# A change to a kernel

A Trainium2 kernel in raw Bass. Each change is traced through the code before it is run; then its result is given, and at the end why.

## The inputs

From the reference program:

~~~python
kernel_name = 'mk_xattn_seq_d1_seqx_r4_4a12cb'
~~~

The reference program's inputs, by name, type and shape:

~~~text
x: float32 [4, 512, 320]
ctx_2048: float32 [4, 512, 512]
fside_Bx4x4_0: float32 [4, 4, 4]
L0_xattn_w_q: float32 [320, 320]
L0_xattn_w_k: float32 [512, 320]
L0_xattn_w_v: float32 [512, 320]
L0_xattn_w_k_ip: float32 [512, 320]
L0_xattn_w_v_ip: float32 [512, 320]
L0_xattn_w_out: float32 [320, 320]
L0_xattn_b_out: float32 [320]
~~~

## The kernel

This version passes the check below. Parts that the changes do not touch are left out, as marked.

~~~python
import concourse.bass as bass
from concourse import mybir
from contextlib import ExitStack
def cross_attention_kernel(
    nc: bass.Bass,
    x: bass.AP,
    x_t: bass.AP,
    ctx_t: bass.AP,
    ctx_ip_t: bass.AP,
    bbox: bass.AP,
    w_q: bass.AP,
    w_k: bass.AP,
    w_v: bass.AP,
    w_k_ip: bass.AP,
    w_v_ip: bass.AP,
    w_out: bass.AP,
    b_out: bass.AP,
    grid: bass.AP,
    eye: bass.AP,
    out: bass.AP,
):
    fp32 = mybir.dt.float32
    bf16 = mybir.dt.bfloat16
    ALU = mybir.AluOpType
    ACT = mybir.ActivationFunctionType
    AX = mybir.AxisListType
    B, S, D = x.shape
    C = ctx_t.shape[1]
    H, DH, NIP = 20, D // 20, 8
    T = ctx_t.shape[2] - NIP
    NEG = -10000.0
    GH = 4
    NG = H // GH
    NT = 4
    QT, KT = S // NT, T // NT
    HT = 128 // DH
    NC = C // 128
    TILES = [(t, min(128, D - 128 * t)) for t in range((D + 127) // 128)]
    ND = len(TILES)
    PAIRS = [(0, 0), (1, 0), (2, 0), (0, 1), (1, 1), (0, 2), (1, 2)]
    SR = DH * len(PAIRS)
    STEPS, SLOTS = NG * NT, GH
    UNITS = STEPS * SLOTS
    LEAD = 6
    WIDE = STEPS - LEAD + 1
    SCALE = float(DH) ** -0.5
    PLAN = {
# ... lines 48 to 53 left out
    FIRST = {21: ("ips_first", 0), 36: ("vip", 0)}
    ENDING = {69: ("den", NG - 2), 70: ("num", NG - 2)}
    PIECES = {"q": ND, "k": NC, "qk": NC, "v": NC, "f": ND, "vip": NC}
    NEXT = ("q", "k", "qk", "v")
    LAST = ("pt", "oip", "f")
    BEFORE_MX = [("q", 0), ("k", 0), ("q", 1), ("k", 1), ("qk", 2), ("kip", 0)]
    PROLOGUE = BEFORE_MX + [("v", i) for i in range(NT - 1)] + [("mt", 0), ("v", NT - 1)]
    WARM_UP = 4
    EPILOGUE = [("pt", 0), ("pt", 1)] + [("oip", i) for i in range(ND)]
    PROJ = [("q", 0), ("k", 0), ("q", 1), ("k", 1), ("qk", 2)]
    NP = len(PROJ)
    def plan(has_last, has_next):
        def kept(task):
            if task[0] in NEXT or task in (("mt", 0), ("ips", 0)):
                return has_next
            return has_last or task[0] not in LAST
# ... lines 70 to 79 left out
    def by_piece(has_last, has_next):
        return {at + c: (task, c) for at, task in plan(has_last, has_next).items()
                for c in range(PIECES.get(task[0], 1))}
    def by_end(has_last, has_next):
        return {at + PIECES.get(task[0], 1) - 1: task for at, task in plan(has_last, has_next).items()}
    def batch_of(task, b):
        if task[0] in NEXT or task in (("mt", 0), ("ips", 0)):
            return b + 1
        return b - 1 if task[0] in LAST else b
    class Turns:
        def __init__(self, tasks, half, odd):
            self.place = {task: n for n, task in enumerate(tasks)}
            self.half, self.odd, self.count = half, odd, len(tasks)
        def has(self, task):
            return task in self.place
        def bank(self, task):
            return (self.place[task] + self.odd) % 2
        def uses(self, task):
            return self.half + (self.place[task] + self.odd) // 2
        def done(self, task):
            return self.half * 2 + self.odd + self.place[task] + 1
    N0 = len(PROLOGUE)
    N1 = len(plan(False, True))
    NB = len(PLAN)
    assert NB % 2 == 0
    def turns(b, has_last, has_next):
        tasks = [plan(has_last, has_next)[at] for at in sorted(plan(has_last, has_next))]
        if not has_last:
            return Turns(tasks, N0 // 2, N0 % 2)
        return Turns(tasks, (N0 + N1) // 2 + (b - 1) * (NB // 2), (N0 + N1) % 2)
    PRO = Turns(PROLOGUE, 0, 0)
    before_end = N0 + N1 + (B - 2) * NB + len(plan(True, False))
    END = turns(B - 1, True, False)
    EPI = Turns(EPILOGUE, before_end // 2, before_end % 2)
    ctx = ExitStack()
    with ctx:
        def sb(name, shape, dt=fp32):
            return ctx.enter_context(nc.sbuf_tensor(name, shape, dt))
        def pb(name):
            return ctx.enter_context(nc.psum_tensor(name, [128, 512], fp32))
        def sem(name):
            return ctx.enter_context(nc.semaphore(name))
# ... lines 122 to 126 left out
        idf = sb("idf", [128, 128])
        idb = sb("idb", [128, 128], bf16)
        pick = sb("pick", [128, 2, GH * DH])
        xT = sb("xT", [128, ND, S])
        cT = sb("cT", [128, NC, T + NIP])
        parts = sb("parts", [128, NP, 3, S], bf16)
        resid = sb("resid", [128, 2, S])
        qst = sb("qst", [128, H, S], bf16)
        kst = sb("kst", [128, H, T], bf16)
        vst = sb("vst", [KT, NT, D])
        vaug = sb("vaug", [KT, NT, H, 2 * DH])
        mrow = sb("mrow", [128, GH * NT])
        mres = sb("mres", [128, GH * NT])
        mparts = sb("mparts", [128, 3 * GH * NT], bf16)
        mT = sb("mT", [3 * GH * NT, 128], bf16)
        P = sb("P", [KT, 2, GH, S])
        og = sb("og", [128, 2, S])
        num = sb("num", [128, ND, S])
        den = sb("den", [128, ND, S])
        denc = sb("denc", [128, 2, GH * S // 128])
        oT = sb("oT", [128, ND, S])
        xres = sb("xres", [128, NT, D])
        ob = sb("ob", [128, NT, D])
        tail_inv = sb("tail_inv", [128, S])
        tail_num = sb("tail_num", [128, S])
        cipT = sb("cipT", [128, NC, B * NIP])
        kipr = sb("kipr", [128, ND, B * NIP])
        kipp = sb("kipp", [128, 3, ND, B * NIP], bf16)
        kipst = sb("kipst", [SR, H, B * NIP], bf16)
        vips = sb("vips", [B * NIP, D])
        vblocks = sb("vblocks", [128, B, ND, 128])
        vb = sb("vb", [128, ND, 128])
        ips = sb("ips", [128, NT, H * NIP])
        ipp = sb("ipp", [128, NT, H * NIP])
        ipmax = sb("ipmax", [128, NT * H])
        ipden = sb("ipden", [128, NT * H])
        pT = sb("pT", [128, 2, S])
        boxes = sb("boxes", [128, B, 4, 4])
        gxy = sb("gxy", [128, NT, 2])
        cmp = sb("cmp", [128, 4, B * NT * 4])
        anyin = sb("anyin", [128, B * NT])
        mask = sb("mask", [128, B, NT, NIP])
        parts_d = nc.dram_tensor("parts_scratch", [NP, 3, 128, S], bf16, kind="Internal").ap()
        kip_d = nc.dram_tensor("kip_scratch", [3, D, B * NIP], bf16, kind="Internal").ap()
        vip_d = nc.dram_tensor("vip_scratch", [B * NIP, D], fp32, kind="Internal").ap()
        den_d = nc.dram_tensor("den_scratch", [NG, GH, S], fp32, kind="Internal").ap()
        og_d = nc.dram_tensor("og_scratch", [NG, GH, 2, DH, S], fp32, kind="Internal").ap()
        st_bank = [pb(f"st_bank{i}") for i in range(2)]
        mx_bank = [pb(f"mx_bank{i}") for i in range(2)]
        pv_bank = [pb(f"pv_bank{i}") for i in range(2)]
        work = [pb(f"work{i}") for i in range(2)]
        wide_bank = st_bank + mx_bank
        tail_bank = mx_bank + st_bank
        x_in, c_in, xres_in = sem("x_in"), sem("c_in"), sem("xres_in")
        wq_in, wk_in, wv_in, wo_in = sem("wq_in"), sem("wk_in"), sem("wv_in"), sem("wo_in")
        wip_in, eye_in, box_in, cip_in, bias_in = (sem("wip_in"), sem("eye_in"), sem("box_in"),
                                                   sem("cip_in"), sem("bias_in"))
        zeroed_v, zeroed_p, idb_made = sem("zeroed_v"), sem("zeroed_p"), sem("idb_made")
        work_done = sem("work_done")
        work_free = [sem(f"work_free{i}") for i in range(2)]
        first_part = sem("first_part")
        parts_made = sem("parts_made")
        second_part = sem("second_part")
        parts_out = [sem(f"parts_out{i}") for i in range(NP)]
        stacked = [sem(f"stacked{t}") for t in range(ND)]
        values_made = sem("values_made")
        mx_done, mx_read = sem("mx_done"), sem("mx_read")
        m_step, m_parts = sem("m_step"), sem("m_parts")
        m_rows = sem("m_rows")
        st_done, exp_done, pv_done = sem("st_done"), sem("exp_done"), sem("pv_done")
        og_made, og_out = sem("og_made"), sem("og_out")
        placed = [sem(f"placed{t}") for t in range(ND)]
        den_in, den_inv, den_out, normed = sem("den_in"), sem("den_inv"), sem("den_out"), sem("normed")
        kip_first, kip_step, kip_parts, kip_out, kip_in = (sem("kip_first"), sem("kip_step"),
                                                           sem("kip_parts"), sem("kip_out"), sem("kip_in"))
        vip_out, vblocks_in, vb_made = sem("vip_out"), sem("vblocks_in"), sem("vb_made")
        box_step, mask_made = sem("box_step"), sem("mask_made")
        ip_masked, ip_max, ip_shifted, ip_exp, ip_step, ip_inv, ip_probs = (
            sem("ip_masked"), sem("ip_max"), sem("ip_shifted"), sem("ip_exp"), sem("ip_step"),
            sem("ip_inv"), sem("ip_probs"))
        res_made, stored = sem("res_made"), sem("stored")
        pick_made = sem("pick_made")
        picked, tail_inverted, tail_normed, tail_made, tail_f, tail_ob = (
            sem("picked"), sem("tail_inverted"), sem("tail_normed"), sem("tail_made"),
                                                         sem("tail_f"), sem("tail_ob"))
        wip = sb("wip", [128, NC, D])
        block = ctx.enter_context(nc.Block())
        @block.sync
        def _(sp):
            def ready(v):
                if not isinstance(v, int):
                    sp.lower_val(v)
                return v
            def after_next(b):
                if isinstance(b, int):
                    return b + 2
                return (b + 2 - b // (B - 2)).with_bounds(min_val=3, max_val=B - 1)
            def load_x(b):
                for t, rows in TILES:
                    sp.dma_start(xT[0:rows, t, :], x_t[b, 128 * t:128 * t + rows]).then_inc(x_in, 16)
            def load_ctx(b):
                sp.dma_start(cT[:, :, :], ctx_t[b].rearrange("(c p) n -> p c n", p=128)).then_inc(c_in, 16)
            def store_parts(i, b):
                cut, read = ready(NP * b + i + 1), ready(16 * 2 * len(PAIRS) * b)
                sp.wait_ge(parts_made, cut)
                if not (isinstance(b, int) and b == 0):
                    sp.wait_ge(stacked[i // 2], read)
                sp.dma_start(parts_d[i].rearrange("i r s -> r i s"), parts[:, i]).then_inc(parts_out[i], 16)
            def fill_stack(kind, t, b, units_done):
                rows = TILES[t][1]
                tile, r = (2 * t + kind, 0) if rows == 128 else (NP - 1, kind * rows)
                stack, width = (qst, S) if kind == 0 else (kst, T)
                stored_parts = ready(16 * (b + 1))
                if units_done is not None:
                    units_done = ready(units_done)
                sp.wait_ge(parts_out[tile], stored_parts)
                if units_done is None:
                    sp.wait_ge(zeroed_p, 2)
                else:
                    sp.wait_ge(st_done, units_done)
                for slot, pair in enumerate(PAIRS):
                    sp.dma_start(
                        stack[slot * DH:(slot + 1) * DH, t * HT:t * HT + rows // DH, :],
                        parts_d[tile, pair[kind], r:r + rows, 0:width].rearrange("(h d) s -> d h s", d=DH),
                    ).then_inc(stacked[t], 16)
            def fill_stacks(t, b, units_done):
                fill_stack(0, t, b, units_done)
                fill_stack(1, t, b, units_done)
            def put_maxima(g, tn):
                which = ("mt", g)
                sp.wait_ge(work_free[tn.bank(which)], tn.uses(which) + 1)
                sp.dma_start(qst[SR:SR + 3, g * GH:(g + 1) * GH, :].rearrange("i h s -> i (h s)"),
                             mT[:, :]).then_inc(m_rows, 16)
            def store_group(b, g):
                n = NG * b + g
                sp.wait_ge(og_made, n + 1)
                sp.dma_start(og_d[g].rearrange("j c d s -> (j c d) s"), og[:, g % 2]).then_inc(og_out, 16)
            def place_output(b, g, tn=None):
                n = NG * b + g
                t, r = g // 2, (g % 2) * GH * DH
                read = ("oip", t)
                over = g % 2 == 0 and tn is not None and tn.has(read)
                stored_group, uses = ready(16 * (n + 1)), ready(tn.uses(read) + 1) if over else None
                sp.wait_ge(og_out, stored_group)
                if over:
                    sp.wait_ge(work_free[tn.bank(read)], uses)
                sp.dma_start(denc[:, g % 2, :], og_d[g, :, 1, 0].rearrange("j (r w) -> j r w", r=128 // GH)).then_inc(den_in, 16)
                sp.dma_start(num[r:r + GH * DH, t, :], og_d[g, :, 0]).then_inc(placed[t], 16)
            def spread_den(b, g):
                n = NG * b + g
                t, r = g // 2, (g % 2) * GH * DH
                sp.wait_ge(den_inv, n + 1)
                sp.dma_start(den_d[g].rearrange("j (r w) -> j r w", r=128 // GH), denc[:, g % 2, :]).then_inc(den_out, 16)
                sp.wait_ge(den_out, 16 * (n + 1))
                sp.dma_start(den[r:r + GH * DH, t, :],
                             den_d[g].unsqueeze(1).broadcast_to([GH, DH, S])).then_inc(placed[t], 16)
            def load_residual(b):
                if not (isinstance(b, int) and b == 0):
                    sp.wait_ge(stored, 16 * NT * b)
                sp.dma_start(xres[:, :, :], x[b].rearrange("(n p) d -> p n d", p=QT)).then_inc(xres_in, 16)
            def store_output(b, i, tn):
                sp.wait_ge(work_free[tn.bank(("f", i))], tn.uses(("f", i)) + 1)
                sp.dma_start(out[b, i * QT:(i + 1) * QT], ob[:, i]).then_inc(stored, 16)
            def stack_ip_keys():
                sp.wait_ge(kip_parts, 1)
                for t, rows in TILES:
                    sp.dma_start(kip_d[:, 128 * t:128 * t + rows].rearrange("i r m -> r i m"),
                                 kipp[0:rows, :, t]).then_inc(kip_out, 16)
                sp.wait_ge(kip_out, 16 * ND)
                for slot, pair in enumerate(PAIRS):
                    sp.dma_start(kipst[slot * DH:(slot + 1) * DH, :, :],
                                 kip_d[pair[1]].rearrange("(h d) m -> d h m", d=DH)).then_inc(kip_in, 16)
            def store_ip_values(tn):
                sp.wait_ge(work_free[tn.bank(("vip", 0))], tn.uses(("vip", 0)) + 1)
                sp.dma_start(vip_d, vips[:, :]).then_inc(vip_out, 16)
            def lay_blocks(heads):
                sp.wait_ge(vip_out, 16)
                sp.wait_ge(zeroed_p, 3)
                for h in heads:
                    t, r = h // HT, h % (2 * HT) * NIP
                    sp.dma_start(vblocks[r:r + NIP, :, t, h % HT * DH:(h % HT + 1) * DH],
                                 vip_d.rearrange("(b k) c -> k b c", k=NIP)[:, :, h * DH:(h + 1) * DH]).then_inc(vblocks_in, 16)
            BLOCKS_AT = (11, 12, 13, 15, 19)
            def iteration(b, has_last, has_next):
                tn = turns(b, has_last, has_next)
                for s in range(STEPS):
                    if s % 4 == 2 and tn.has(("mt", (s + 2) // 4 % NG)):
                        put_maxima((s + 2) // 4 % NG, tn)
                    if s == 0 and has_last:
                        store_group(b - 1, NG - 1)
                        place_output(b - 1, NG - 1)
                    if s == 2 and has_last:
                        spread_den(b - 1, NG - 1)
                        fill_stacks(2, b, UNITS * b)
                    if s > 5 and s % 4 == 1 and (has_next or s < 17):
                        spread_den(b, s // 4 - 2)
                    if s == 10 and not has_last:
                        store_ip_values(tn)
                    if s == 16 and not has_next:
                        spread_den(b, 2)
                    if s == 17 and has_next:
                        store_group(b, NG - 2)
                        fill_stack(1, 1, b + 1, UNITS * b + 64)
                    if s == 18 and has_next:
                        place_output(b, NG - 2, tn)
                        sp.wait_ge(work_done, tn.done(("v", NT - 1)))
                        load_ctx(after_next(b))
                    if s == 4 and has_next:
                        store_parts(0, b + 1)
                        store_parts(1, b + 1)
                    if s == (17 if has_next else 13) and has_last:
                        for i in range(NT - 1 if has_next else NT):
                            store_output(b - 1, i, tn)
                    if s == 8 and has_next:
                        fill_stacks(0, b + 1, UNITS * b + 32)
                        for i in range(2, NP):
                            store_parts(i, b + 1)
                    if s == 8 and has_next:
                        sp.wait_ge(work_done, tn.done(("qk", 2)))
                        load_x(after_next(b))
                    if s == 13 and not has_next:
                        store_group(b, 2)
                    if s in (6, 10, 14):
                        if s == 14 and not has_next:
                            load_residual(b)
                        else:
                            store_group(b, s // 4 - 1)
                        place_output(b, s // 4 - 1, tn)
                    if s == 16 and has_next:
                        fill_stack(0, 1, b + 1, UNITS * b + 64)
                    if s == STEPS - 1:
                        if has_last and has_next:
                            store_output(b - 1, NT - 1, tn)
                        if has_next:
                            spread_den(b, NG - 2)
                    if not has_last and s in BLOCKS_AT:
                        n = BLOCKS_AT.index(s) * GH
                        lay_blocks(range(n, n + GH))
                if has_next:
                    load_residual(b)
            sp.dma_start(wq[:, 0:2, :], w_q[0:256].rearrange("(t p) d -> p t d", p=128)).then_inc(wq_in, 16)
            sp.dma_start(wq[0:TILES[-1][1], ND - 1, :], w_q[256:D]).then_inc(wq_in, 16)
            load_x(0)
            load_ctx(0)
            sp.dma_start(cipT[:, :, :], ctx_ip_t.rearrange("(c p) m -> p c m", p=128)).then_inc(cip_in, 16)
            sp.dma_start(idf[:, :], eye).then_inc(eye_in, 16)
            store_parts(0, 0)
            store_parts(1, 0)
            fill_stacks(0, 0, None)
            for i in range(2, NP):
                store_parts(i, 0)
            fill_stacks(1, 0, None)
            put_maxima(0, PRO)
            sp.wait_ge(m_rows, 16)
            load_x(1)
            sp.wait_ge(work_done, PRO.done(("v", NT - 1)))
            load_ctx(1)
            fill_stacks(2, 0, None)
            stack_ip_keys()
            for t, rows in TILES:
                sp.dma_start(wo[0:rows, t, :], w_out[128 * t:128 * t + rows]).then_inc(wo_in, 16)
            sp.dma_start(bias[:, :], b_out.unsqueeze(0).broadcast_to([128, D])).then_inc(bias_in, 16)
            iteration(0, False, True)
            with sp.Fori(1, B - 1) as b:
                iteration(b, True, True)
            iteration(B - 1, True, False)
            for i in range(NT):
                sp.wait_ge(tail_ob, i + 1)
                sp.dma_start(out[B - 1, i * QT:(i + 1) * QT], ob[:, i]).then_inc(stored, 16)
            sp.wait_ge(stored, 16 * NT * B)
            for t in range(ND):
                sp.wait_ge(stacked[t], 16 * 2 * len(PAIRS) * B)
        @block.tensor
        def _(pe):
            def taken(tasks, which, tn):
                other = [t for t in tasks if tn.bank(t) != tn.bank(which)]
                if other:
                    last = max(other, key=lambda t: tn.place[t])
                    pe.wait_ge(work_free[tn.bank(last)], tn.uses(last) + 1)
            def piece(which, c, b, tn):
                kind, i = which
                bank = work[tn.bank(which)]
                uses = tn.uses(which)
                ends = c == PIECES.get(kind, 1) - 1
                if c == 0 and not (isinstance(uses, int) and uses == 0):
                    pe.wait_ge(work_free[tn.bank(which)], uses)
                if kind == "q":
                    if i == 0 and c == 0:
                        pe.wait_ge(x_in, 16 * ND * (b + 1))
                    last = nc.tensor.matmul(bank[:, :], wq[:, c, 128 * i:128 * (i + 1)],
                                            xT[:, c, :], start=(c == 0), stop=ends)
                elif kind == "k":
                    if i == 0 and c == 0:
                        pe.wait_ge(c_in, 16 * (b + 1))
                    last = nc.tensor.matmul(bank[:, :], wk[:, c, 128 * i:128 * (i + 1)],
                                            cT[:, c, :], start=(c == 0), stop=ends)
                elif kind == "qk":
                    if c < ND:
                        nc.tensor.matmul(bank[0:64, :], wq[:, c, 128 * i:D], xT[:, c, :],
                                         start=(c == 0), stop=(c == ND - 1))
                    last = nc.tensor.matmul(bank[64:128, :], wk[:, c, 128 * i:D], cT[:, c, :],
                                            start=(c == 0), stop=ends)
                elif kind == "v":
                    last = nc.tensor.matmul(bank[0:KT, 0:D], cT[:, c, i * KT:(i + 1) * KT], wv[:, c, :],
                                            start=(c == 0), stop=ends)
                elif kind == "mt":
                    pe.wait_ge(m_parts, NG * b + i + 1)
# ... lines 434 to 462 left out
                elif kind in ("den", "num"):
                    pe.wait_ge(og_made, NG * b + i + 1)
                    pe.wait_ge(pick_made, 1)
                    last = nc.tensor.matmul(bank[64:64 + GH * DH, :], pick[:, 1 if kind == "den" else 0, :],
                                            og[:, i % 2, :], start=True, stop=True)
                elif kind == "kip":
# ... lines 469 to 482 left out
            def task(which, b, tn):
                for c in range(PIECES.get(which[0], 1)):
                    piece(which, c, b, tn)
            def st(b, s, j, wide, first_wide):
# ... lines 487 to 495 left out
                elif not (isinstance(i, int) and i < 2):
                    pe.wait_ge(exp_done, i - 1)
                bank = wide_bank[j] if wide else st_bank[j % 2]
                nc.tensor.matmul(bank[0:KT, :], kst[:, h, kt * KT:(kt + 1) * KT], qst[:, h, :],
                                 start=True, stop=True).then_inc(st_done, 1)
            def mx(b, u, j):
                g, n = u // NT, u % NT
                h = g * GH + j
                i = UNITS * b + u * SLOTS + j
                if n == 0 and j == 0 and g % 2 == 0:
                    pe.wait_ge(stacked[g // 2], 16 * 2 * len(PAIRS) * (b + 1))
                if not (isinstance(i, int) and i < 2):
                    pe.wait_ge(mx_read, i - 1)
                nc.tensor.matmul(mx_bank[j % 2][:, 0:T], qst[0:SR, h, n * QT:(n + 1) * QT], kst[0:SR, h, :],
                                 start=True, stop=True).then_inc(mx_done, 1)
            def pv(b, s):
                g, kt = s // NT, s % NT
                if kt == 0:
                    pe.wait_ge(values_made, NG * b + g + 1)
                    earlier = NG * b + g - {0: 1, 1: 3}.get(g, 2)
                    if not (isinstance(earlier, int) and earlier < 0):
                        pe.wait_ge(og_made, earlier + 1)
                pe.wait_ge(exp_done, UNITS * b + (s + 1) * SLOTS)
                for j in range(GH):
                    last = nc.tensor.matmul(pv_bank[g % 2][32 * j:32 * (j + 1), :], vaug[:, kt, g * GH + j, :],
                                            P[:, s % 2, j, :], start=(kt == 0), stop=(kt == NT - 1))
                last.then_inc(pv_done, 1)
            def iteration(b, has_last, has_next):
                tn = turns(b, has_last, has_next)
                pieces = by_piece(has_last, has_next)
                for s in range(STEPS):
                    wide = not has_next and s >= WIDE
                    if not has_next and s == STEPS - 1:
                        for which in EPILOGUE[:2]:
                            task(which, b, EPI)
                    for j in range(SLOTS):
                        st(b, s, j, wide, wide and s == WIDE)
                        u = s + LEAD
                        if u < STEPS:
                            mx(b, u, j)
                        elif has_next:
                            mx(b + 1, u - STEPS, j)
                        if s * SLOTS + j in pieces:
                            which, c = pieces[s * SLOTS + j]
                            piece(which, c, batch_of(which, b), tn)
                        if j == (3 if wide else 1):
                            if s > 0:
                                pv(b, s - 1)
                            elif has_last:
                                pv(b - 1, STEPS - 1)
                if not has_next:
                    task(("oip", 0), b, EPI)
                    pv(b, STEPS - 1)
            pe.wait_ge(zeroed_v, 1)
            for _ in range(WARM_UP):
# ... lines 551 to 583 left out
            def tail_project(i, t):
                return nc.tensor.matmul(tail_bank[i][:, 0:D], oT[:, t, i * QT:(i + 1) * QT], wo[:, t, :],
                                        start=(t == 0), stop=(t == ND - 1))
# ... lines 587 to 595 left out
        def _(act):
            def copy_out(dst, src, which, tn):
                nc.scalar.activation(dst, src, ACT.Copy).then_inc(work_free[tn.bank(which)], 1)
# ... lines 599 to 633 left out
            def exp(b, s, j, wide):
                i = UNITS * b + s * SLOTS + j
                act.wait_ge(st_done, i + 1)
                step = STEPS * b + s
                if j == 0 and not (isinstance(step, int) and step < 2):
                    act.wait_ge(pv_done, step - 1)
                bank = wide_bank[j] if wide else st_bank[j % 2]
                nc.scalar.activation(P[:, s % 2, j, :], bank[0:KT, :], ACT.Exp,
                                     scale=SCALE).then_inc(exp_done, 1)
            def take_output(b, g):
                n = NG * b + g
                act.wait_ge(pv_done, NT * (n + 1))
                earlier = n - {0: 1, 1: 3}.get(g, 2)
                if not (isinstance(earlier, int) and earlier < 0):
                    act.wait_ge(og_out, 16 * (earlier + 1))
                nc.scalar.activation(og[:, g % 2, :], pv_bank[g % 2][:, :], ACT.Copy).then_inc(og_made, 1)
            def iteration(b, has_last, has_next):
                tn = turns(b, has_last, has_next)
                tasks = by_end(has_last, has_next)
                for s in range(STEPS):
                    wide = not has_next and s >= WIDE
                    for j in range(SLOTS):
                        exp(b, s, j, wide)
                        if s * SLOTS + j in tasks:
                            which = tasks[s * SLOTS + j]
                            task(which, batch_of(which, b), tn)
                        if j == (3 if wide else 2) and s % NT == 0:
                            if s > 0:
                                take_output(b, s // NT - 1)
                            elif has_last:
                                take_output(b - 1, NG - 1)
                        if (s, j) == ((17, 0) if has_next else (16, 0)):
                            act.wait_ge(ip_shifted, b + 1)
                            nc.scalar.activation(ipp[:, :, :], ipp[:, :, :], ACT.Exp).then_inc(ip_exp, 1)
                if not has_next:
                    take_output(b, NG - 1)
# ... lines 670 to 685 left out
        def _(dve):
            def task(which, b, tn):
# ... lines 688 to 692 left out
                if which in PROJ:
# ... lines 694 to 696 left out
                    if not (isinstance(n, int) and n < 2):
                        dve.wait_ge(parts_made, n if p == 0 else n - 1)
                    nc.vector.tensor_tensor(resid[:, p % 2, :], bank[:, :], parts[:, p, 0, :],
                                            ALU.subtract).then_inc(free, 1)
# ... lines 701 to 706 left out
                elif kind == "oip":
                    rows = TILES[i][1]
                    dve.wait_ge(work_done, tn.done(which))
                    dve.wait_ge(normed, ND * b + i + 1)
                    nc.vector.tensor_tensor(oT[0:rows, i, :], bank[0:rows, :], num[0:rows, i, :],
                                            ALU.add).then_inc(free, 1)
                elif kind == "f":
                    dve.wait_ge(work_done, tn.done(which))
                    if i == 0:
                        dve.wait_ge(res_made, b + 1)
                    nc.vector.tensor_tensor(ob[:, i, :], bank[:, 0:D], xres[:, i, :], ALU.add).then_inc(free, 1)
                elif kind == "pt":
                    dve.wait_ge(work_done, tn.done(which))
                    cols = min(128, H * NIP - 128 * i)
                    nc.vector.tensor_copy(pT[0:cols, i, :], bank[0:cols, :]).then_inc(free, 1)
                elif kind == "den":
                    dve.wait_ge(work_done, tn.done(which))
                    nc.vector.reciprocal(tail_inv[64:128, :], bank[64:128, :]).then_inc(free, 1)
                elif kind == "num":
                    dve.wait_ge(work_done, tn.done(which))
                    den_ = ("den", i)
                    dve.wait_ge(work_free[tn.bank(den_)], tn.uses(den_) + 1)
                    nc.vector.tensor_tensor(num[64:128, i // 2, :], bank[64:128, :], tail_inv[64:128, :],
                                            ALU.mult).then_inc(free, 1)
                elif kind == "kip":
                    w = B * NIP
                    dve.wait_ge(kip_first, ND)
                    for t, rows in TILES:
                        nc.vector.tensor_tensor(kipr[0:rows, t], bank[0:rows, t * w:(t + 1) * w],
                                                kipp[0:rows, 0, t], ALU.subtract).then_inc(kip_step, 1)
                    dve.wait_ge(kip_step, ND)
                    for t, rows in TILES:
                        nc.vector.tensor_copy(kipp[0:rows, 1, t], kipr[0:rows, t]).then_inc(kip_step, 1)
                    dve.wait_ge(kip_step, 2 * ND)
                    for t, rows in TILES:
                        last = nc.vector.tensor_tensor(kipp[0:rows, 2, t], kipr[0:rows, t], kipp[0:rows, 1, t], ALU.subtract)
                        if t < ND - 1:
                            last.then_inc(kip_step, 1)
                    last.then_inc(kip_parts, 1)
                    dve.wait_ge(kip_parts, 1)
                    nc.vector.memset(kipr[0:1, 0, 0:1], 0.0).then_inc(free, 1)
            def row_max(b, u, j):
                n = u % NT
                i = UNITS * b + u * SLOTS + j
                dve.wait_ge(mx_done, i + 1)
                nc.vector.tensor_reduce(mrow[:, j * NT + n:j * NT + n + 1], mx_bank[j % 2][:, 0:T],
                                        axis=AX.X, op=ALU.max).then_inc(mx_read, 1)
            def cut_maxima(b, g):
                n = NG * b + g
                w = GH * NT
                dve.wait_ge(mx_read, UNITS * b + (g + 1) * NT * SLOTS)
                nc.vector.tensor_scalar(mparts[:, 0:w], mrow[:, :], -1.0, None, ALU.mult).then_inc(m_step, 1)
                dve.wait_ge(m_step, 3 * n + 1)
                nc.vector.scalar_tensor_tensor(out=mres[:, :], in0=mrow[:, :], scalar=-1.0, in1=mparts[:, 0:w],
                                               op0=ALU.mult, op1=ALU.subtract).then_inc(m_step, 1)
                dve.wait_ge(m_step, 3 * n + 2)
                nc.vector.tensor_copy(mparts[:, w:2 * w], mres[:, :]).then_inc(m_step, 1)
                dve.wait_ge(m_step, 3 * n + 3)
                nc.vector.tensor_tensor(mparts[:, 2 * w:3 * w], mres[:, :], mparts[:, w:2 * w],
                                        ALU.subtract).then_inc(m_parts, 1)
            def lay_values(b, g, tn):
                if g == 0:
                    for i in (NT - 2, NT - 1):
                        dve.wait_ge(work_free[tn.bank(("v", i))], tn.uses(("v", i)) + 1)
                if isinstance(b, int) and b == 0:
                    dve.wait_ge(zeroed_p, 4)
                else:
                    dve.wait_ge(pv_done, STEPS * (b - 1) + NT * (g + 1))
                nc.vector.tensor_copy(
                    vaug[:, :, g * GH:(g + 1) * GH, 0:DH],
                    vst[:, :, g * GH * DH:(g + 1) * GH * DH].rearrange("p n (h d) -> p n h d", d=DH)).then_inc(values_made, 1)
            def invert_den(b, g):
                dve.wait_ge(den_in, 16 * (NG * b + g + 1))
                nc.vector.reciprocal(denc[:, g % 2, :], denc[:, g % 2, :]).then_inc(den_inv, 1)
            LAY = {(16, 2): 0, (17, 0): 1, (17, 2): 2, (18, 3): 3}
            def iteration(b, has_last, has_next):
                tn = turns(b, has_last, has_next)
                tasks = by_end(has_last, has_next)
                for s in range(STEPS):
                    for j in range(SLOTS):
                        u = s + LEAD
                        if u < STEPS:
                            row_max(b, u, j)
                        elif has_next:
                            row_max(b + 1, u - STEPS, j)
                        if j == SLOTS - 1 and s % NT == 1:
                            if u < STEPS:
                                cut_maxima(b, u // NT)
                            elif has_next:
                                cut_maxima(b + 1, u // NT - NG)
                        if s * SLOTS + j in tasks:
                            which = tasks[s * SLOTS + j]
                            task(which, batch_of(which, b), tn)
                        if (s, j) == (1, 0) and has_last:
                            lay_values(b, NG - 1, None)
                        if has_next and (s, j) in LAY:
                            lay_values(b + 1, LAY[s, j], tn)
                        if (s, j) == (2, 3) and has_last:
                            invert_den(b - 1, NG - 1)
                        if s > 4 and (s % NT, j) == (0, 2) and (has_next or s < 16):
                            invert_den(b, s // NT - 2)
                        if (s, j) == (15, 2) and not has_next:
                            invert_den(b, 2)
                        if (s, j) == (STEPS - 1, 2) and has_next:
                            invert_den(b, NG - 2)
                        if (s, j) == ((16, 0) if has_next else (14, 2)):
                            dve.wait_ge(ip_masked, b + 1)
                            nc.vector.tensor_reduce(ipmax[:, :], ipp[:, :, :].rearrange("p n (h k) -> p (n h) k", k=NIP),
                                                    axis=AX.X, op=ALU.max).then_inc(ip_max, 1)
                        if (s, j) == ((18, 0) if has_next else (16, 2)):
                            dve.wait_ge(ip_exp, b + 1)
                            nc.vector.tensor_reduce(ipden[:, :], ipp[:, :, :].rearrange("p n (h k) -> p (n h) k", k=NIP),
                                                    axis=AX.X, op=ALU.add).then_inc(ip_step, 1)
                        if (s, j) == ((19, 1) if has_next else (17, 0)):
                            dve.wait_ge(ip_step, b + 1)
                            nc.vector.reciprocal(ipden[:, :], ipden[:, :]).then_inc(ip_inv, 1)
            nc.vector.memset(pT[:, 1, :], 0.0).then_inc(zeroed_v, 1)
            for padded in (xT, wq, wo, oT):
                nc.vector.memset(padded[TILES[-1][1]:128, ND - 1, :], 0.0).then_inc(zeroed_v, 1)
            dve.wait_ge(box_in, 32)
            for e, (corner, axis, op) in enumerate(((0, 0, ALU.is_ge), (1, 1, ALU.is_ge), (2, 0, ALU.is_le), (3, 1, ALU.is_le))):
                for b in range(B):
                    nc.vector.tensor_tensor(
                        cmp[:, e, 16 * b:16 * (b + 1)].rearrange("p (n m) -> p n m", n=NT),
                        gxy[:, :, axis:axis + 1].broadcast_to([128, NT, 4]),
                        boxes[:, b, :, corner].unsqueeze(1).broadcast_to([128, NT, 4]), op).then_inc(box_step, 1)
            dve.wait_ge(box_step, 4 * B)
            nc.vector.tensor_tensor(cmp[:, 0], cmp[:, 0], cmp[:, 1], ALU.mult).then_inc(box_step, 1)
            nc.vector.tensor_tensor(cmp[:, 2], cmp[:, 2], cmp[:, 3], ALU.mult).then_inc(box_step, 1)
            dve.wait_ge(box_step, 4 * B + 2)
            nc.vector.tensor_tensor(cmp[:, 0], cmp[:, 0], cmp[:, 2], ALU.mult).then_inc(box_step, 1)
            dve.wait_ge(box_step, 4 * B + 3)
            inside = cmp[:, 0].rearrange("p (n m) -> p n m", m=4)
            nc.vector.tensor_reduce(anyin[:, :], inside, axis=AX.X, op=ALU.max).then_inc(box_step, 1)
            mask_rows = mask[:, :, :, :].rearrange("p b n k -> p (b n) k")
            nc.vector.tensor_scalar(mask_rows[:, :, 4:8], inside, 1.0, -NEG, ALU.subtract, ALU.mult).then_inc(mask_made, 1)
            dve.wait_ge(box_step, 4 * B + 4)
            nc.vector.tensor_scalar(mask_rows[:, :, 0:4], anyin[:, :].unsqueeze(2).broadcast_to([128, B * NT, 4]),
                                    NEG, None, ALU.mult).then_inc(mask_made, 1)
            for which in BEFORE_MX:
                task(which, 0, PRO)
            dve.wait_ge(eye_in, 16)
            nc.vector.tensor_copy(idb[:, :], idf[:, :]).then_inc(idb_made, 1)
            nc.vector.tensor_copy(pick[:, :, :].rearrange("p c (j d) -> p c j d", j=GH),
                                  idf[:, :].rearrange("p (j c d) -> p c j d", c=2, d=DH)).then_inc(pick_made, 1)
            for u in range(NT):
                for j in range(SLOTS):
                    row_max(0, u, j)
            cut_maxima(0, 0)
            for u in range(NT, LEAD):
                for j in range(SLOTS):
                    row_max(0, u, j)
            for g in range(NG):
                lay_values(0, g, PRO)
            iteration(0, False, True)
            with dve.Fori(1, B - 1) as b:
                iteration(b, True, True)
            iteration(B - 1, True, False)
            def tail_invert(i):
                q = slice(i * QT, (i + 1) * QT)
                nc.vector.reciprocal(tail_inv[0:rows, q], pv_bank[1][0:rows, q]).then_inc(tail_inverted, 1)
            def tail_heads(i):
                q = slice(i * QT, (i + 1) * QT)
                dve.wait_ge(tail_inverted, i + 1)
                nc.vector.tensor_tensor(tail_num[0:rows, q], pv_bank[0][0:rows, q], tail_inv[0:rows, q],
                                        ALU.mult).then_inc(tail_normed, 1)
                dve.wait_ge(tail_normed, i + 1)
                nc.vector.tensor_tensor(oT[0:rows, ND - 1, q], work[EPI.bank(("oip", ND - 1))][0:rows, q],
                                        tail_num[0:rows, q], ALU.add).then_inc(tail_made, 1)
            def tail_output(i):
                dve.wait_ge(tail_f, i + 1)
                nc.vector.tensor_tensor(ob[:, i, :], tail_bank[i][:, 0:D], xres[:, i, :], ALU.add).then_inc(tail_ob, 1)
            rows = GH * DH
            task(("pt", 0), B - 1, EPI)
            task(("pt", 1), B - 1, EPI)
            dve.wait_ge(work_free[END.bank(("num", NG - 2))], END.uses(("num", NG - 2)) + 1)
            task(("oip", 0), B - 1, EPI)
# ... lines 884 to 901 left out
        def _(pool):
            def cut(p, b, tn):
                n = NP * b + p
                pool.wait_ge(second_part, n + 1)
                if not (isinstance(b, int) and b == 0):
                    pool.wait_ge(parts_out[p], 16 * b)
                nc.gpsimd.tensor_tensor(out=parts[:, p, 2, :], in0=resid[:, p % 2, :], in1=parts[:, p, 1, :],
                                        op=ALU.subtract).then_inc(parts_made, 1)
            def normalise(b, t):
                rows = TILES[t][1]
                pool.wait_ge(placed[t], (b + 1) * (64 if t < 2 else 32))
                nc.gpsimd.tensor_tensor(out=num[0:rows, t], in0=num[0:rows, t], in1=den[0:rows, t],
                                        op=ALU.mult).then_inc(normed, 1)
            def add_bias(b):
                pool.wait_ge(xres_in, 16 * (b + 1))
                nc.gpsimd.tensor_tensor(out=xres[:, :, :], in0=xres[:, :, :],
                                        in1=bias[:, :].unsqueeze(1).broadcast_to([128, NT, D]),
                                        op=ALU.add).then_inc(res_made, 1)
            heads = ipp[:, :, :].rearrange("p n (h k) -> p (n h) k", k=NIP)
            def mask_scores(b, tn):
                pool.wait_ge(work_free[tn.bank(("ips", 4))], tn.uses(("ips", 4)) + 1)
                if tn.has(("pt", 1)):
                    pool.wait_ge(work_done, tn.done(("pt", 1)))
                for n in range(NT):
                    last = nc.gpsimd.tensor_tensor(
                        out=ipp[:, n].rearrange("p (h k) -> p h k", k=NIP),
                        in0=ips[:, n].rearrange("p (h k) -> p h k", k=NIP),
                        in1=mask[:, b, n, :].unsqueeze(1).broadcast_to([128, H, NIP]), op=ALU.add)
                last.then_inc(ip_masked, 1)
            def shift(b):
                pool.wait_ge(ip_max, b + 1)
                nc.gpsimd.tensor_tensor(out=heads, in0=heads, in1=ipmax[:, :].unsqueeze(2).broadcast_to([128, NT * H, NIP]),
                                        op=ALU.subtract).then_inc(ip_shifted, 1)
            def probabilities(b):
                pool.wait_ge(ip_inv, b + 1)
                nc.gpsimd.tensor_tensor(out=heads, in0=heads, in1=ipden[:, :].unsqueeze(2).broadcast_to([128, NT * H, NIP]),
                                        op=ALU.mult).then_inc(ip_probs, 1)
            def lay_ip_values(b, tn):
                if isinstance(b, int) and b == 0:
                    pool.wait_ge(vblocks_in, 16 * H)
                if tn.has(("oip", 2)):
                    pool.wait_ge(work_done, tn.done(("oip", 2)))
                nc.gpsimd.tensor_copy(vb[:, :, :], vblocks[:, b, :, :]).then_inc(vb_made, 1)
            def iteration(b, has_last, has_next):
                tn = turns(b, has_last, has_next)
                if has_last:
                    if not has_next:
                        normalise(b - 1, 2)
                        add_bias(b - 1)
                if has_next:
                    for p in range(NP):
                        cut(p, b + 1, tn)
                        if p == 1 and has_last:
                            normalise(b - 1, 2)
                        if p == 2 and has_last:
                            add_bias(b - 1)
                if has_next:
                    normalise(b, 0)
                    mask_scores(b, tn)
                else:
                    mask_scores(b, tn)
                    normalise(b, 0)
                    lay_ip_values(b, tn)
                shift(b)
                probabilities(b)
                if has_next:
                    normalise(b, 1)
                    lay_ip_values(b, tn)
                else:
                    pool.wait_ge(placed[1], 64 * (b + 1) - 32)
                    nc.gpsimd.tensor_tensor(out=num[0:GH * DH, 1], in0=num[0:GH * DH, 1], in1=den[0:GH * DH, 1],
                                            op=ALU.mult).then_inc(normed, 1)
                    add_bias(b)
            pair_of_ones = 1.0 + 0x3F80 / 2.0 ** 23
# ... lines 976 to 990 left out
_INS = ['fside_Bx4x4_0', 'L0_xattn_w_q', 'L0_xattn_w_k', 'L0_xattn_w_v',
        'L0_xattn_w_k_ip', 'L0_xattn_w_v_ip', 'L0_xattn_w_out', 'L0_xattn_b_out']
def kernel(**inputs):
# ... lines 994 to 999 left out
    def give(name, a):
        arrays[name] = a
        args.append(nc.dram_tensor(name, a.shape, _mybir.dt.from_np(a.dtype), kind="ExternalInput").ap())
# ... lines 1003 to 1012 left out
    def line(n):
        c = _np.arange(n, dtype=_np.float32) * (_np.float32(1) / _np.float32(n - 1))
        c[-1] = 1
        return c
# ... lines 1017 to 1021 left out
    args.append(nc.dram_tensor("out_0_dram", shape, _mybir.dt.float32, kind="ExternalOutput").ap())
# ... lines 1023 to 1026 left out
~~~

## The check

Each version is built for the chip and then run in the instruction-level simulator with its race detector on. The run must end, and the outputs must be finite and agree with the reference within bounds. A version can fail by a data race, a semaphore race, a deadlock, NaN or inf, wrong values, a read of memory that it has not written, or a refusal by the build. The simulator fills memory that was never written with NaN and refuses most reads of bytes that still belong to an earlier tile.

## Change 1, to the kernel above

~~~diff
--- before.py
+++ after.py
@@ -196,7 +196,8 @@
         st_done, exp_done, pv_done = sem("st_done"), sem("exp_done"), sem("pv_done")
         og_made, og_out = sem("og_made"), sem("og_out")
         placed = [sem(f"placed{t}") for t in range(ND)]
-        den_in, den_inv, den_out, normed = sem("den_in"), sem("den_inv"), sem("den_out"), sem("normed")
+        den_in = [sem("den_in_even"), sem("den_in_odd")]
+        den_inv, den_out, normed = sem("den_inv"), sem("den_out"), sem("normed")
         kip_first, kip_step, kip_parts, kip_out, kip_in = (sem("kip_first"), sem("kip_step"),
                                                            sem("kip_parts"), sem("kip_out"), sem("kip_in"))
         vip_out, vblocks_in, vb_made = sem("vip_out"), sem("vblocks_in"), sem("vb_made")
@@ -270,7 +271,7 @@
                 sp.wait_ge(og_out, stored_group)
                 if over:
                     sp.wait_ge(work_free[tn.bank(read)], uses)
-                sp.dma_start(denc[:, g % 2, :], og_d[g, :, 1, 0].rearrange("j (r w) -> j r w", r=128 // GH)).then_inc(den_in, 16)
+                sp.dma_start(denc[:, g % 2, :], og_d[g, :, 1, 0].rearrange("j (r w) -> j r w", r=128 // GH)).then_inc(den_in[g % 2], 16)
                 sp.dma_start(num[r:r + GH * DH, t, :], og_d[g, :, 0]).then_inc(placed[t], 16)
             def spread_den(b, g):
                 n = NG * b + g
@@ -315,6 +316,8 @@
                     if s == 0 and has_last:
                         store_group(b - 1, NG - 1)
                         place_output(b - 1, NG - 1)
+                    if s == 1 and has_last:
+                        spread_den(b - 1, NG - 2)
                     if s == 2 and has_last:
                         spread_den(b - 1, NG - 1)
                         fill_stacks(2, b, UNITS * b)
@@ -354,11 +357,8 @@
                         place_output(b, s // 4 - 1, tn)
                     if s == 16 and has_next:
                         fill_stack(0, 1, b + 1, UNITS * b + 64)
-                    if s == STEPS - 1:
-                        if has_last and has_next:
-                            store_output(b - 1, NT - 1, tn)
-                        if has_next:
-                            spread_den(b, NG - 2)
+                    if s == STEPS - 1 and has_last and has_next:
+                        store_output(b - 1, NT - 1, tn)
                     if not has_last and s in BLOCKS_AT:
                         n = BLOCKS_AT.index(s) * GH
                         lay_blocks(range(n, n + GH))
@@ -776,7 +776,8 @@
                     vaug[:, :, g * GH:(g + 1) * GH, 0:DH],
                     vst[:, :, g * GH * DH:(g + 1) * GH * DH].rearrange("p n (h d) -> p n h d", d=DH)).then_inc(values_made, 1)
             def invert_den(b, g):
-                dve.wait_ge(den_in, 16 * (NG * b + g + 1))
+                a_batch = NG // 2 + 1 if g % 2 == 0 else NG // 2
+                dve.wait_ge(den_in[g % 2], 16 * (a_batch * b + g // 2 + 1))
                 nc.vector.reciprocal(denc[:, g % 2, :], denc[:, g % 2, :]).then_inc(den_inv, 1)
             LAY = {(16, 2): 0, (17, 0): 1, (17, 2): 2, (18, 3): 3}
             def iteration(b, has_last, has_next):
@@ -807,8 +808,8 @@
                             invert_den(b, s // NT - 2)
                         if (s, j) == (15, 2) and not has_next:
                             invert_den(b, 2)
-                        if (s, j) == (STEPS - 1, 2) and has_next:
-                            invert_den(b, NG - 2)
+                        if (s, j) == (0, 3) and has_last:
+                            invert_den(b - 1, NG - 2)
                         if (s, j) == ((16, 0) if has_next else (14, 2)):
                             dve.wait_ge(ip_masked, b + 1)
                             nc.vector.tensor_reduce(ipmax[:, :], ipp[:, :, :].rearrange("p n (h k) -> p (n h) k", k=NIP),
~~~

### Trace

1. Hunks in order.
   - Semaphores: `den_in` becomes a list of two, even and odd.
   - `place_output`: the `denc[:, g % 2, :]` load increments `den_in[g % 2]`.
   - sync `iteration`: adds `spread_den(b - 1, NG - 2)` at s == 1 when `has_last`.
   - sync s == STEPS - 1: removes `spread_den(b, NG - 2)` and keeps `store_output(b - 1, NT - 1, tn)`.
   - `invert_den`: waits on the parity semaphore, counted with `a_batch`.
   - vector `iteration`: `invert_den(b, NG - 2)` at (19, 2) becomes `invert_den(b - 1, NG - 2)` at (0, 3).

2. Numbers: H = 20, GH = 4, so NG = 5, NG - 2 = 3, NG - 1 = 4, STEPS = 20. `qk` writes `bank[0:64]` from columns 256 to D, so D = 320, DH = 16, ND = 3, GH * DH = 64. Group 3 has t = 1, r = 64, `denc` slot 1. Group 4 has t = 2, `denc` slot 0.

3. Do the parity counts match? Even groups 0, 2, 4 give three increments a batch, and `a_batch` = 5 // 2 + 1 = 3. Batch 0 waits are 16, 32, 48. Batch 1 group 0 waits 16 * (3 + 0 + 1) = 64, the fourth even load. Odd groups 1, 3 have `a_batch` = 2: 16, 32, then 48, 64. In the last batch, group 3 has no place (its `den` task reads PSUM), and groups 0, 1, 2 wait 16(3b+1), 16(2b+1), 16(3b+2). All match.

4. Can a wait be met by another load's partial increments? The Trainium skill's DMA page warns that two in-flight DMAs on one semaphore can do this. Group 3 is loaded at s = 18, and group 4 at the next s = 0, before group 3 is spread. They now use different semaphores, which is what the split supplies. Even loads in a row: group 0 at s = 6, spread at 9; group 2 at 14, spread at 17; group 4 at next 0, spread at 2; group 0 at 6. Each spread waits `den_inv` >= n + 1, whose inversion waited for the load. Odd: group 1 at 10, spread at 13; group 3 at 18, spread at next 1; group 1 at 10. In the last batch group 2 is spread at 16. No two loads of one parity overlap.

5. `den_inv` order: vector inverts 0 at (8, 2), 1 at (12, 2), 2 at (16, 2), 3 at next (0, 3), 4 at next (2, 3). The sync side spreads in the same order, 9, 13, 17, 1, 2. `den_inv, n + 1` therefore names the right inversion each time. `den_out` is waited in full inside every spread, so it never has two in flight.

6. Is `denc` overwritten early? Slot 0 gets group 4 at s = 0. Its former content, group 2, left with `sp.wait_ge(den_out, 16 * (n + 1))` at s = 17. Slot 1 gets group 1 at s = 10, after group 3's `den_out` wait at s = 1. Both are closed.

7. `den[64:128, 1]` and `den_d[3]` are now written at s = 1 of iteration b + 1. Their earlier reader is `normalise(b - 1, 1)`, plus the earlier spread load. At s = 14 of iteration b, `place_output(b, 2, tn)` waited for `work_free` of ("oip", 1), whose vector task waits `normed`, which follows `placed[1]` at 64 a batch. So both old reads are finished. In iteration 1 there is no earlier batch.

8. `placed[1]` totals: num 2, den 2, num 3, den 3 are 64 for a batch. The pool waits `(b + 1) * 64`. The next increment, num 2 of the following batch at s = 14, is held by the same ("oip", 1) wait. The last batch waits 64(b+1) - 32, met by num 2 and den 2. This holds because the moved den 3 of B - 2 is waited by `normalise(B - 2, 1)` earlier on the pool.

9. Is there a new cycle? Pool `normalise(b, 1)` now needs the spread at sync s = 1 of iteration b + 1. That needs vector (0, 3), and sync s = 0 needs `og_made` of group 4 from scalar (0, 2). Scalar needs `pv(b, 19)`, issued by tensor at s = 0, j = 1. Vector needs `mx_done` through `mx(b + 1, 6, 3)`.

10. What could hold those on the pool? Work behind `normalise(b, 1)` is `lay_ip_values(b)` (`vb_made`) and `cut(0, b + 2)`. A projection task waits `parts_made` at n - 1, and n for p = 0. For p = 0 and p = 1 this is NP * (b + 2), all cuts made in the previous iteration before `normalise(b, 1)`. For p = 2 it is one more, which needs the stalled cut. `q` has 3 pieces and `k` NC pieces, so the third projection cannot end by slot 3, whichever comes first.

11. An `oip` piece on tensor would need the new `vb`, behind the stalled normalise. The positions in `PLAN`, and its wait, are left out. Harm would need an oip in slots 0 to 2 before `mx` for j = 3, or a vector oip task ending by slot 3. `EPILOGUE` shows two `pt` tasks go first, and those need `ipden` inverted at (19, 1), then the pool's multiply. The `pt` tasks need only `ip_probs`, which precedes `normalise(b, 1)`. `place_output(b, 0, tn)` expects oip 0 only by s = 6. The printed lines show no such early oip, though this stays unseen, also for the shifted last plan.

12. Sync between s = 18 and s = 1: `load_ctx`, `store_output` of f 3, `load_residual` waiting `stored`, in iteration 0 `lay_blocks` at s = 19, and at s = 0 group 4's store and load. None needs `normalise(b, 1)` of the current batch. The group 3 load precedes them, so vector (0, 3) is not held by them. Later cuts start after s = 1 and `store_parts` stands at s = 4, so no loop forms there. `normalise(b, 2)` follows cut 1 and needs the spread at s = 2. Even if vector met p = 2 before (2, 3), that needs only cut 0, released by s = 1.

13. Ends of the loop: iteration 0 has no `has_last`, so nothing is spread for batch -1. Batches 0 to B - 2 are each spread once in iterations 1 to B - 1, the last included. Batch B - 1 group 3 uses the `den` and `num` tasks. `num[64:128, 1]` written at piece 70 follows the vector's oip 1 of B - 2.

14. Names and build: the printed uses of `den_in` are all indexed. The change adds one semaphore. The new expressions have the same form as the old. No operand shape changes.

15. Weighing: counts, buffer reuse and loop ends close. The riskiest new access is group 4's load issued before group 3 is inverted, closed by `den_in[g % 2]` and separate `denc` slots. The remaining doubt is an unseen early oip in the plan, which would deadlock. The forecast is a pass.

Verdict before the run: it passes the check (chance of passing: 87 in 100).

### Result

The version passed the check.

## Why change 1 passed

A near version failed with a semaphore race:

~~~text
SemaphoreRace: DVE (I-4460) waits for semaphore $143 den_in >= 64, which can be met by SP (I-269) (incremented it to 64) and also by SP (I-296) (incremented it to 80): on hardware the wait may pass after either.
~~~

From that version to this one:

~~~diff
--- before.py
+++ after.py
@@ -197,5 +197,6 @@
         og_made, og_out = sem("og_made"), sem("og_out")
         placed = [sem(f"placed{t}") for t in range(ND)]
-        den_in, den_inv, den_out, normed = sem("den_in"), sem("den_inv"), sem("den_out"), sem("normed")
+        den_in = [sem("den_in_even"), sem("den_in_odd")]
+        den_inv, den_out, normed = sem("den_inv"), sem("den_out"), sem("normed")
         kip_first, kip_step, kip_parts, kip_out, kip_in = (sem("kip_first"), sem("kip_step"),
                                                            sem("kip_parts"), sem("kip_out"), sem("kip_in"))
@@ -271,5 +272,5 @@
                 if over:
                     sp.wait_ge(work_free[tn.bank(read)], uses)
-                sp.dma_start(denc[:, g % 2, :], og_d[g, :, 1, 0].rearrange("j (r w) -> j r w", r=128 // GH)).then_inc(den_in, 16)
+                sp.dma_start(denc[:, g % 2, :], og_d[g, :, 1, 0].rearrange("j (r w) -> j r w", r=128 // GH)).then_inc(den_in[g % 2], 16)
                 sp.dma_start(num[r:r + GH * DH, t, :], og_d[g, :, 0]).then_inc(placed[t], 16)
             def spread_den(b, g):
@@ -776,5 +777,6 @@
                     vst[:, :, g * GH * DH:(g + 1) * GH * DH].rearrange("p n (h d) -> p n h d", d=DH)).then_inc(values_made, 1)
             def invert_den(b, g):
-                dve.wait_ge(den_in, 16 * (NG * b + g + 1))
+                a_batch = NG // 2 + 1 if g % 2 == 0 else NG // 2
+                dve.wait_ge(den_in[g % 2], 16 * (a_batch * b + g // 2 + 1))
                 nc.vector.reciprocal(denc[:, g % 2, :], denc[:, g % 2, :]).then_inc(den_inv, 1)
             LAY = {(16, 2): 0, (17, 0): 1, (17, 2): 2, (18, 3): 3}
~~~

The easiest place to break is group 3's denominator load. `place_output(b, NG - 2, tn)` issues it at s == 18. Its inversion now comes at `(s, j) == (0, 3)` of the next iteration, while sync at s == 0 already issues group 4's load. Nothing makes that second load wait for group 3's `invert_den`, and sync has no wait on `den_in`.

In the near version both loads increment one `den_in`. The vector wait for batch 0, group 3 is 16 * (0 + 3 + 1) = 64, and group 4 raises the count to 80. This matches the message: `den_in >= 64` met by the increment to 64 and also by the one to 80.

Here `.then_inc(den_in[g % 2], 16)` sends group 3 to odd and group 4 to even. `a_batch` gives 3 even and 2 odd counts a batch, so this wait becomes odd >= 32, which group 4 cannot feed. Within one parity, each load is issued only after sync has waited `den_inv` for the previous one: group 2 is spread at s == 17 before group 4 loads, and group 3 at s == 1 before group 1 loads at s == 10.

The deciding rule comes from the message. The Trainium skill's DMA page supports it: a later DMA's engine completions can fill an earlier DMA's count on a shared semaphore.

The trace in hindsight. The forecast was right. Step 4 decided it, with the counts in step 3 and the inversion order in step 5; it named the hazard that the near run then reported. Recounted: even waits 16, 32, 48, then 64; odd 16, 32, then 48, 64; `placed[1]` 64 a batch. Steps 10 and 11 rested partly on the left-out plan, and step 11 inferred the absence of an early `oip` from `EPILOGUE`; the pass settles the feared deadlock for this build in the simulator. Step 13's claim that the `num` task follows `oip` 1 also needs that plan; the run reported no race there. Chip behaviour was not run.

To carry over. When a wait is moved later past the issue of another DMA on the same semaphore, check whether that DMA's increments can meet it. If the semaphore is split by parity, recount increments per batch for each half and confirm that in each half a load that a wait does not count comes after that wait, or after the loads it counts have completed.
